# A change to a kernel

A Trainium2 kernel in raw Bass. Each change is traced through the code before it is run; then its result is given, and at the end why.

## The inputs

The reference program's inputs, by name, type and shape:

~~~text
x: float32 [4, 1024, 512]
itok_B_0_15: int32 [4]
itok_B_0_7: int32 [4]
condB_tauraws: float32 [4]
cond_256: float32 [4, 128]
condB_bn2: float32 [4]
cond_1024: float32 [4, 512]
L0_cond_fc1_w: float32 [2048, 512]
L0_cond_fc1_b: float32 [2048]
L0_cond_fc2_w: float32 [384, 2048]
L0_cond_fc2_b: float32 [384]
L0_cond_experts_w: float32 [16, 128, 2048]
L0_cond_experts_b: float32 [16, 128]
L1_cond_weight: float32 [8, 512, 512]
L1_cond_bias: float32 [8, 512]
L2_cond_tau_ctx: float32 []
L2_cond_Wg: float32 [512, 1024]
L2_cond_bg: float32 [512]
L2_cond_Wn1: float32 [128, 512]
L2_cond_bn1: float32 [128]
L2_cond_Wsoma: float32 [512, 512]
L2_cond_bsoma: float32 [512]
L2_cond_Wtemp: float32 [512, 512]
L2_cond_btemp: float32 [512]
L2_cond_Wout: float32 [512, 512]
L2_cond_gamma: float32 [512]
L2_cond_beta: float32 [512]
L3_cond_weight: float32 [16, 512, 512]
L3_cond_bias: float32 [16, 512]
~~~

## The kernel

This version passes the check below. Parts that the changes do not touch are left out, as marked.

~~~python
import numpy as np
import concourse.bass as bass
from concourse import mybir
from contextlib import ExitStack
F32 = mybir.dt.float32
F32R = mybir.dt.float32r
I32 = mybir.dt.int32
ALU = mybir.AluOpType
ACT = mybir.ActivationFunctionType
AX = mybir.AxisListType
P = 128
B, SEQ, DIM = 4, 1024, 512
HID, EXPERTS, SUBJECTS = 2048, 16, 8
TAUS = 4
TOK = 512
HALVES = SEQ // TOK
NT = B * HALVES
KC = DIM // P
HC = HID // P
SH = KC - 1
KIB = 1024
SMALL = dict(fc1_b=HC, fc2_b=KC - 1, taus=1 + TAUS, blend=KC * TAUS, wn2=TAUS, bn1=1, bn2=1, bg=KC, bsoma=KC,
             btemp=KC, gamma=KC, beta=KC)
def build(nc, x, tok16, tok8, small, fc1_w, fc2_w, exp_w, exp_b, l1_w, l1_b, wg, wn1, wsoma, wtemp, wout,
          l3_w, l3_b, out):
    x2_dram = nc.dram_tensor("x2_dram", [NT, P, KC, TOK], F32, kind="Internal").ap()
    mod_dram = nc.dram_tensor("mod_dram", [NT, TAUS, TOK], F32, kind="Internal").ap()
    ctx = ExitStack()
    with ctx:
        base = (nc.sbuf_base + 63) // 64 * 64
        constants_at = [base + 204 * KIB]
        def place(name, kib, shape, dt=F32):
            return nc.alloc_sbuf_tensor_at(name, [P] + shape, dt, offset=base + int(kib * KIB))
        def const(name, n, dt=F32):
            at = constants_at[0]
            constants_at[0] += (4 * n + 31) // 32 * 32
            assert constants_at[0] <= nc.sbuf_usable_end
            return nc.alloc_sbuf_tensor_at(name, [P, n], dt, offset=at)
        def sem(name):
            return ctx.enter_context(nc.semaphore(name))
        NB = KC + SH + 1
        CHUNK_KIB = 2 * NB * P * 4 // KIB
# ... lines 43 to 48 left out
        EARLY = 8
# ... lines 50 to 93 left out
        ones = const("ones", P)
        ident = const("ident", P)
        bank = [ctx.enter_context(nc.psum_tensor(f"bank{i}", [P, TOK], F32)) for i in range(8)]
        acc = bank[0:KC]
        RING_A = bank[KC:8]
        s_idx = sem("s_idx")
        s_small = sem("s_small")
        s_pick = sem("s_pick")
        s_st = [sem(f"s_st{s}") for s in range(2)]
        s_early = [sem(f"s_early{s}") for s in range(EARLY)]
        s_sthi = sem("s_sthi")
        s_stlo = sem("s_stlo")
        s_cen = sem("s_cen")
        s_xld = [sem(f"s_xld{s}") for s in range(2)]
        s_x0 = [sem(f"s_x0{c}") for c in range(KC)]
        s_xhi = sem("s_xhi")
        s_xlo = sem("s_xlo")
        s_fc1 = sem("s_fc1")
        s_gelu = sem("s_gelu")
        s_hhi = sem("s_hhi")
        s_hlo = sem("s_hlo")
        s_fc2 = sem("s_fc2")
        s_x1 = sem("s_x1")
        s_x1hi = sem("s_x1hi")
        s_x1lo = sem("s_x1lo")
        s_x2 = sem("s_x2")
        s_x2st = sem("s_x2st")
        s_xt = [[sem(f"s_xt{s}{c}") for c in range(KC)] for s in range(3)]
        s_l3w = sem("s_l3w")
        s_w3hi = sem("s_w3hi")
        s_w3lo = sem("s_w3lo")
        s_cst = sem("s_cst")
        s_chain = sem("s_chain")
        s_exp = sem("s_exp")
        s_id = sem("s_id")
        s_pe = {k: sem("s_pe_" + k) for k in
                ("L1", "N1", "SO", "MO", "WG", "TE", "OU", "SS", "RB", "L3")}
        s_x2free = sem("s_x2free")
        s_x2hi = sem("s_x2hi")
        s_x2lo = sem("s_x2lo")
        s_ctx = sem("s_ctx")
        s_ctxl = sem("s_ctxl")
        s_ctxhi = sem("s_ctxhi")
        s_ctxlo = sem("s_ctxlo")
        s_h1 = sem("s_h1")
        s_soma = sem("s_soma")
        s_mod = sem("s_mod")
        s_mst = sem("s_mst")
        s_mld = sem("s_mld")
        s_wgt = sem("s_wgt")
        s_gated = sem("s_gated")
        s_drive = sem("s_drive")
        s_trace = sem("s_trace")
        s_tracel = sem("s_tracel")
        s_blend0 = sem("s_blend0")
        s_blend = sem("s_blend")
        s_temphi = sem("s_temphi")
        s_templo = sem("s_templo")
        s_gate = sem("s_gate")
        s_spk = sem("s_spk")
        s_spkhi = sem("s_spkhi")
        s_spklo = sem("s_spklo")
        s_o = sem("s_o")
        s_sq = sem("s_sq")
        s_ssq = sem("s_ssq")
        s_std = sem("s_std")
        s_rstd = sem("s_rstd")
        s_diag = sem("s_diag")
        s_z = sem("s_z")
        s_x3 = sem("s_x3")
        s_x3hi = sem("s_x3hi")
        s_x3lo = sem("s_x3lo")
        s_y = sem("s_y")
        s_out = [sem(f"s_out{c}") for c in range(KC)]
        class Waits:
            def __init__(self, eng):
                self.eng, self.seen = eng, {}
            def __call__(self, s, value):
                if value > self.seen.get(s.name, 0):
                    self.seen[s.name] = value
                    self.eng.wait_ge(s, value)
        UNITS = NT * HC
        CONST_UNIT = HC + 10
        L1_UNIT = 5
        SPLIT_UNIT = HC - KC - 1
        STAGES = []
        def stage_weights(parts, hi, lo, unit, free=None, center=False):
            STAGES.append((parts, hi, lo, unit, free, center))
            return len(STAGES)
        def blocks(n):
            return lambda st: st[:, :].rearrange("p (c n) -> p c n", n=P)[:, n[0]:n[1], :]
        def whole(st):
            return st[:, :]
        fc1_staged, fc2_staged, exp_staged, l1_staged = {}, {}, {}, {}
        for j in range(HC + 2):
            if j < HC:
                fc1_staged[j] = stage_weights([(blocks((0, KC)), lambda e, s, j=j: fc1_w[j])],
                                              wa[:, j, 0, 0:KC, :], wa[:, j, 1, 0:KC, :], max(j - 3, -1))
            if j >= 2:
                fc2_staged[j - 2] = stage_weights(
                    [(blocks((0, SH)), lambda e, s, j=j - 2: fc2_w[j]),
                     (blocks((SH, KC)), lambda e, s, j=j - 2: exp_w[bass.ds(e[0], 1), :, j:j + 1, :]
                      .rearrange("e p a n -> p (e a) n"))],
                    wa[:, j - 2, 0, KC:NB, :], wa[:, j - 2, 1, KC:NB, :], j - 2)
        for b in range(B):
            if b:
                for q in range(0, HC, KC):
                    t = HALVES * b - 1
                    n = stage_weights([(blocks((0, KC)), lambda e, s, b=b, q=q:
                                        exp_w[bass.ds(e[b], 1), :, q:q + KC, :].rearrange("e p a n -> p (e a) n"))],
                                      wa[:, q:q + KC, 0, NB - 1, :], wa[:, q:q + KC, 1, NB - 1, :],
                                      HC * t + q + KC + 3, (s_fc2, HC * t + q + KC))
                    for j in range(q, q + KC):
                        exp_staged[b, j] = n
            for c in range(KC):
                l1_staged[b] = stage_weights(
                    [(whole, lambda e, s, b=b, c=c: l1_w[bass.ds(s[b], 1), :, c:c + 1, :]
                      .rearrange("e p c n -> p (e c n)"))],
                    l1_hl[:, c, 0, :], l1_hl[:, c, 1, :],
                    HALVES * HC * b + L1_UNIT + KC + c if b else HC + c // 2,
                    (s_pe["L1"], KC * HALVES * b) if b else (s_stlo, EARLY))
        b_staged = {}
        for name, dram, hl, kib, n_in in (("WG", wg, wg_hl, 32, 2 * KC), ("N1", wn1, wn1_hl, 64, 1),
                                          ("SO", wsoma, wsoma_hl, 96, KC), ("TE", wtemp, wtemp_hl, 184, KC),
                                          ("OU", wout, wout_hl, 112, KC)):
            for c in range(n_in):
                chunk = kib // CHUNK_KIB + c // 2
                src = lambda e, s, d=dram, c=c: d[:, c, :]
                if name == "N1":
                    hi, lo = [hl[:, a, :, :].rearrange("p c n -> p (c n)") for a in range(2)]
                    src = lambda e, s, d=dram: d.rearrange("p c n -> p (c n)")
                else:
                    hi, lo = hl[:, c, 0, :], hl[:, c, 1, :]
                unit, free = UNITS - HC + chunk + 3, (s_fc2, UNITS - HC + chunk + 1)
                if name == "SO" and c >= 2:
                    unit = UNITS + 1
                if name == "TE":
                    free = (s_pe["L1"], KC * NT)
                if name in ("TE", "OU"):
                    unit = UNITS + 2 + (c if name == "TE" else KC + c) // 2
                b_staged[name, c] = stage_weights([(whole, src)], hi, lo, unit, free, center=name == "OU")
            b_staged[name] = b_staged[name, n_in - 1]
        def stage_of(n):
            return stage_early[n] if n < EARLY else stage[n % 2]
        staged_count, loaded = [0, 0], []
        for n, entry in enumerate(STAGES):
            if n < EARLY:
                loaded.append((s_early[n], 16 * len(entry[0])))
            else:
                staged_count[n % 2] += 16 * len(entry[0])
                loaded.append((s_st[n % 2], staged_count[n % 2]))
        centered = [n for n, entry in enumerate(STAGES) if entry[5]]
        split_behind = {}
        for n, entry in enumerate(STAGES):
            split_behind.setdefault(entry[3], []).append(n)
        assert [n for u in sorted(split_behind) for n in split_behind[u]] == list(range(len(STAGES)))
        CHUNKS = dict(L1=KC, N1=1, SO=KC, MO=1, WG=KC, TE=KC, OU=KC, SS=1, RB=1, L3=KC)
        LAG = dict(N1=0, MO=0, WG=0, SO=0, TE=1, OU=1, SS=1, RB=1, L3=2)
        READ = dict(L1=s_x2, N1=s_h1, SO=s_soma, MO=s_mod, WG=s_gated, TE=s_spk, SS=s_std, RB=s_z, L3=s_y)
        def chunk_read(k, i, m):
            if k == "fc1":
                return s_hlo, i + 1
            if k == "fc2":
                return s_x1, KC * i + m + 1
            if k == "OU":
                return (s_ssq, SH * i + m) if m else (s_sq, KC * i + 1)
            return READ[k], KC * (i + 1) if k == "RB" else CHUNKS[k] * i + m + 1
        def blended(q):
            n, d = divmod(q, TAUS)
            return (s_blend, (TAUS - 1) * n + d) if d else (s_blend0, n + 1)
        LAG.update(X2H=-1, X2L=-1, CTXH=0, CTX=0, WX=0, WGa=0, WGb=0, WGc=0, BL=0, TEMPH=0, TEMPL=0, SPK=1,
                   SPKH=1, SPKL=1, SUMSQ=1, Z=2, X3=2, X3H=2, X3L=2, W3H=2, W3L=2)
        PARTS = dict(CHUNKS, CTX=2, SUMSQ=1)
        def steps(text):
            found = []
            for word in text.split():
                name, _, parts = word.partition(".")
                k, _, i = name.partition("@")
                parts = [int(m) for m in parts] or range(PARTS.get(k, KC))
                found += [(k, int(i) if i else LAG[k], m) for m in parts]
            return found
        def behind(texts):
            return {UNITS - 5 + n: steps(text) for n, text in enumerate(texts)}
        def rounds(usual, early, first, other):
            had = set(first).union(*early.values())
            order = list(first)
            for r in range(1, NT + 2):
                for k, lag, m in steps(other.get(r, usual)):
                    step = k, r - lag, m
                    if 0 <= r - lag < NT and step not in had:
                        order.append(step)
                        had.add(step)
            return order
        LAST = NT - 1
        PE_A = behind(["", "", "N1@0", "MO@0 WG@0.0", "WG@0.1", "WG@0.2", "WG@0.3"])
        PE_ORDER = rounds(
            "N1 WX.0 MO TE WG OU L3 SS SO.01 RB SO.23",
            PE_A, steps(f"""L1@{LAST} SO@0
                            N1@1 WX@1.0 MO@1 WX@1.12 TE@0 WG@1 OU@0 SO@1.01 SS@0 SO@1.23 RB@0
                            N1@2 WX@2.0 MO@2 WX@2.12"""),
            {NT: "TE L3.01 OU L3.2 SS L3.3 RB"})
        ACT_A = behind(["X2H@0.01", "X2H@0.23 CTXH@0.01", "CTXH@0.23 N1@0", "MO@0 WG@0.0 BL@0.0", "W3H@0",
                        f"WG@0.1 X1H@{LAST} ST:SO@0.23 WG@0.2 BL@0.1 WG@0.3"])
        ACT_ORDER = rounds(
            """N1 TEMPH@1.3 MO CTXH.01 TE.0 CTXH.23 TE.1 WG.0 TE.2 BL.0 TE.3 SPKH.01 W3H WG.1 SPKH.23 WG.2
               BL.1 WG.3 X3H OU BL.2 SS SO.0 BL.3 SO.1 TEMPH.01 X2H SO.23 TEMPH.2""",
            ACT_A, steps("""BL@0.2 ST:TE@0.01 SO@0.01 X2H@1 N1@1 BL@0.3 SO@0.23 MO@1 ST:TE@0.23 TEMPH@0
                            CTXH@1 ST:OU@0.01 TE@0 ST:OU@0.23 SPKH@0"""),
            {1: """WG.0 BL.0 WG.123 OU.01 BL.1 OU.23 SO.01 BL.2 SS X2H SO.23 N1@-1 TEMPH.01 BL.3 TEMPH.2""",
             NT: "TEMPH@1.3 W3H TE.01 X3H TE.23 SPKH OU SS"})
        V_A = behind(["X2L@0.01", "X2L@0.23 CTX@0.0", "CTX@0.1", "WGa@0.0", "WGb@0.0 WGc@0.0 W3L@0",
                      f"X1@{LAST} X1L@{LAST} ST:SO@0.23 WG@0.1"])
        V_ORDER = rounds(
            """Z X3 CTX SPK.01 WGa.0 SPK.2 WGb.0 WGc.0 SPK.3 SPKL W3L WG.1 X3L WGa.2 SUMSQ WGb.2 WGc.2 L3 SS
               WGa.3 WGb.3 X2L WGc.3 TEMPL""",
            V_A, steps(f"""WGa@0.2 L1@{LAST}.01 WGb@0.2 WGc@0.2 L1@{LAST}.23 X2L@1 ST:TE@0.01 WG@0.3
                           ST:TE@0.23 TEMPL@0 CTX@1 CEN:OU@0.01 ST:OU@0.01 SPK@0.01 CEN:OU@0.2 SPK@0.2
                           CEN:OU@0.3 SPK@0.3 ST:OU@0.23 SPKL@0"""),
            {1: "WG.01 SUMSQ WGa.2 SS WGb.2 X2L WGc.2 WG.3 TEMPL",
             NT: "Z X3 SPK.01 W3L X3L SPK.23 SPKL L3.01 SUMSQ L3.2 SS L3.3",
             NT + 1: "Z.0 X3.0 Z.1 X3L.0 X3.1 Z.2 X3L.1 X3.2 Z.3 X3L.2 X3.3 X3L.3 L3"})
        bank_of, before, holder = {}, {}, [None] * 8
        def take(key, n):
            bank_of[key], before[key], holder[n] = bank[n], holder[n], key
        ring = []
        for u in range(UNITS + 2):
            t, j = divmod(u, HC)
            if u < UNITS:
                ring.append(("fc1", u, 0))
            if 0 < t < NT and L1_UNIT <= j < L1_UNIT + KC:
                ring.append(("L1", t - 1, j - L1_UNIT))
            ring += PE_A.get(u, [])
        for n, key in enumerate(ring):
            take(key, KC + n % KC)
        for n in range(KC):
            holder[n] = ("fc2", NT - 1, n)
        waiting = list(range(KC)) + [KC + (len(ring) + q) % KC for q in range(KC)]
        begun = set()
        for k, i, m in PE_ORDER:
            key = ("WG" if k == "WX" else k, i, m)
            if key in bank_of:
                begun.discard(key)
                n = holder.index(key)
            else:
                def late(n):
                    if holder[n][0] == "WG" and holder[n][2] == KC - 1:
                        return (k in ("L3", "SS", "SO", "RB") or
                                i in (1, 2) and (k == "N1" or key[0] == "WG" and m == 0))
                    return holder[n] in begun or k in ("N1", "WX", "MO", "TE") and holder[n][0] == "RB"
                n = next(n for n in waiting if not late(n))
                take(key, n)
                if k == "WX":
                    begun.add(key)
            waiting.remove(n)
            waiting.append(n)
        block = ctx.enter_context(nc.Block())
        @block.sync
        def _(eng):
            wait = Waits(eng)
            def load_part(n, part):
                columns_of, source = STAGES[n][0][part]
                eng.dma_start(columns_of(stage_of(n)), source(expert, subject)).then_inc(loaded[n][0], 16)
            def load_stage(n):
                wait(s_stlo, n - 1)
                for part in range(len(STAGES[n][0])):
                    load_part(n, part)
            expert = subject = None
            eng.dma_start(idx[0:1, 0:B], tok16).then_inc(s_idx, 16)
            eng.dma_start(idx[0:1, B:2 * B], tok8).then_inc(s_idx, 16)
            load_part(0, 0)
            for c in range(KC):
                eng.dma_start(x_raw[0][:, c, :], x[0, :, c, :]).then_inc(s_x0[c], 16)
            load_part(1, 0)
            load_part(2, 0)
            wait(s_idx, 32)
            expert = [nc.sync.value_load(idx[0:1, b:b + 1], min_val=0, max_val=EXPERTS - 1) for b in range(B)]
            subject = [nc.sync.value_load(idx[0:1, B + b:B + b + 1], min_val=0, max_val=SUBJECTS - 1)
                       for b in range(B)]
            for n in range(3, EARLY + 2):
                for part in range(len(STAGES[n][0])):
                    load_part(n, part)
            def load_x(t):
                if t >= 2:
                    wait(s_x2st, 16 * (t - 1))
                eng.dma_start(x_raw[t % 2][:, :, :], x[t]).then_inc(s_xld[t % 2], 16)
            def store_x2(t):
                wait(s_x2, KC * (t + 1))
                eng.dma_start(x2_dram[t], x_raw[t % 2][:, :, :]).then_inc(s_x2st, 16)
            def load_xt_part(i, c):
                eng.dma_start(xt[i % 3][:, c, :], x2_dram[i, :, c, :]).then_inc(s_xt[i % 3][c], 16)
            def load_xt(i):
                if i == 0:
                    wait(s_x2st, 16 * (NT - 1))
                elif i == 1:
                    wait(s_pe["L1"], KC * NT)
                else:
                    wait(s_x2st, 16 * NT)
                for c in range(KC):
                    load_xt_part(i, c)
            def load_l3w(b):
                if b:
                    wait(s_pe["L3"], KC * HALVES * b)
                else:
                    wait(s_fc2, UNITS - HC + 2)
                eng.dma_start(l3w_raw[:, :, 1, :], l3_w[bass.ds(expert[b], 1), :, :, :]
                              .rearrange("e p c n -> p (e c) n")).then_inc(s_l3w, 16)
            transfers = [(STAGES[n - 2][3], lambda n=n: load_stage(n)) for n in range(EARLY + 2, len(STAGES))]
            transfers.append((3, lambda: load_x(1)))
            for t in range(NT - 1):
                done = HC * (t + 1) + L1_UNIT + KC
                transfers.append((done, lambda t=t: store_x2(t)))
                if t + 2 < NT:
                    transfers.append((done + 0.5, lambda t=t: load_x(t + 2)))
            transfers.append((UNITS - HC + L1_UNIT + KC + 0.5, lambda: load_xt(0)))
            transfers.append((UNITS - HC + L1_UNIT + KC + 0.6, lambda: load_l3w(0)))
            transfers.append((UNITS + 1, lambda: load_xt(1)))
            transfers.append((UNITS + 1.5, lambda: store_x2(NT - 1)))
            transfers.append((UNITS + 2.5, lambda: load_xt(2)))
            for _, transfer in sorted(transfers, key=lambda v: v[0]):
                transfer()
            for r in range(NT + 2):
                i = r - LAG["L3"]
                if i < 0:
                    continue
                if i % HALVES == HALVES - 1 and i + 1 < NT:
                    load_l3w((i + 1) // HALVES)
                for c in range(KC):
                    wait(s_y, KC * i + c + 1)
                    eng.dma_start(out[i, :, c, :], xt[i % 3][:, c, :]).then_inc(s_out[c], 16)
                    if c and i + 3 < NT:
                        wait(s_out[c - 1], 16 * (i + 1))
                        load_xt_part(i + 3, c - 1)
                if i + 3 < NT:
                    wait(s_out[KC - 1], 16 * (i + 1))
                    load_xt_part(i + 3, KC - 1)
            for c in range(KC):
                wait(s_out[c], 16 * NT)
            wait(s_x2st, 16 * NT)
        @block.gpsimd
        def _(eng):
            wait = Waits(eng)
            eng.dma_start(small_sb[:, :], small).then_inc(s_small, 16)
            eng.memset(ident[:, :], 0.0).then_inc(s_id, 1)
            wait(s_id, 1)
            eng.affine_select(out=ident[:, :], in_=ident[:, :], compare_op=ALU.not_equal, fill=1.0, base=0,
                              pattern=[[-1, P]], channel_multiplier=1).then_inc(s_id, 1)
            wait(s_idx, 32)
            expert = [nc.gpsimd.value_load(idx[0:1, b:b + 1], min_val=0, max_val=EXPERTS - 1) for b in range(B)]
            subject = [nc.gpsimd.value_load(idx[0:1, B + b:B + b + 1], min_val=0, max_val=SUBJECTS - 1)
                       for b in range(B)]
            for b in range(B):
                eng.dma_start(exp_b_sb[:, b:b + 1], exp_b[bass.ds(expert[b], 1), :].rearrange("e p -> p e")
                              ).then_inc(s_pick, 16)
                eng.dma_start(l1_b_sb[:, b * KC:(b + 1) * KC],
                              l1_b[bass.ds(subject[b], 1), :, :].rearrange("e p c -> p (e c)")
                              ).then_inc(s_pick, 16)
                eng.dma_start(l3_b_sb[:, b * KC:(b + 1) * KC],
                              l3_b[bass.ds(expert[b], 1), :, :].rearrange("e p c -> p (e c)")
                              ).then_inc(s_pick, 16)
            for i in range(NT):
                wait(s_mod, i + 1)
                eng.dma_start(mod_dram[i], mod_row[0:TAUS, :]).then_inc(s_mst, 16)
                wait(s_mst, 16 * (i + 1))
                if i:
                    wait(s_drive, KC * TAUS * i)
                else:
                    wait(s_fc2, UNITS - HC + 10)
                eng.dma_start(mod_t[:, :, :], mod_dram[i:i + 1, :, :].to_broadcast([P, TAUS, TOK])
                              ).then_inc(s_mld, 16)
        @block.scalar
        def _(eng):
            wait = Waits(eng)
            def stage_hi(n):
                parts, hi, _, _, free, center = STAGES[n]
                wait(*loaded[n])
                if center:
                    wait(s_cen, 3 * (centered.index(n) + 1))
                if free:
                    wait(*free)
                src = stage_of(n)[:, :]
                if len(hi.shape) == 3:
                    src = src.rearrange("p (c n) -> p c n", n=P)
                eng.activation(hi, src, ACT.Copy).then_inc(s_sthi, 1)
            def x_hi(t, c):
                if t:
                    wait(s_xld[t % 2], 16 * ((t + 1) // 2))
                else:
                    wait(s_x0[c], 16)
                if t >= 2:
                    wait(s_pe["L1"], KC * (t - 1))
                eng.activation(x_hl[t % 2][:, 0, c, :], x_raw[t % 2][:, c, :], ACT.Copy).then_inc(s_xhi, 1)
            def x1_hi(t, c):
                wait(s_x1, KC * t + c + 1)
                wait(s_fc1, HC * (t + 1))
                eng.activation(x_hl[t % 2][:, 0, c, :], x_raw[t % 2][:, c, :], ACT.Copy).then_inc(s_x1hi, 1)
            def x2_hi(i, c):
                wait(s_xt[i % 3][c], 16 * (i // 3 + 1))
                if i and c < SH:
                    wait(s_x2free, SH * (i - 1) + c + 1)
                elif i:
                    wait(s_pe["SO"], KC * i)
                else:
                    wait(s_fc2, UNITS - HC + 4)
                eng.activation(x2_hl[:, 0, c, :], xt[i % 3][:, c, :], ACT.Copy).then_inc(s_x2hi, 1)
            def step(k, i, m):
                if k == "X2H":
                    return x2_hi(i, m)
                if k == "X1H":
                    return x1_hi(i, m)
                if k.startswith("ST:"):
                    return stage_hi(b_staged[k[3:], m] - 1)
                n = CHUNKS.get(k, KC) * i + m
                if k in CHUNKS:
                    ps = bank_of[k, i, m]
                    wait(s_pe[k], n + 1)
                if k == "SS":
                    if i:
                        wait(s_rstd, i)
                    eng.activation(std[:, :], ps[:, 0:TOK // P], ACT.Sqrt, bias=eps_sb[:, 0:1],
                                   scale=1.0 / DIM).then_inc(s_std, 1)
# ... lines 514 to 522 left out
                elif k == "N1":
# ... lines 524 to 527 left out
                    if i > 2:
                        wait(s_pe["L3"], KC * (i - 2))
                    eng.activation(h1[:, :], ps[:, :], ACT.Gelu, bias=bn1_sb[:, 0:1]).then_inc(s_h1, 1)
                elif k == "MO":
                    eng.activation(mod_row[0:TAUS, :], ps[0:TAUS, :], ACT.Tanh, bias=bn2_sb[0:TAUS, 0:1],
                                   scale=0.5).then_inc(s_mod, 1)
                elif k == "WG":
                    eng.activation(ps[:, :], ps[:, :], ACT.Tanh, bias=bg_sb[:, m:m + 1],
                                   scale=0.5).then_inc(s_wgt, 1)
                elif k == "TEMPH":
                    wait(s_x2st, 16 * NT)
                    wait(*blended(TAUS * n + TAUS - 1))
                    if i:
                        wait(s_pe["OU"], KC * i)
                    eng.activation(ts_hi[:, m, :], temporal[:, m, :], ACT.Copy).then_inc(s_temphi, 1)
                elif k == "TE":
                    eng.activation(ps[:, :], ps[:, :], ACT.Tanh, bias=btemp_sb[:, m:m + 1],
                                   scale=0.5).then_inc(s_gate, 1)
                elif k == "SPKH":
                    wait(s_spk, n + 1)
                    wait(s_pe["TE"], KC * (i + 1))
                    eng.activation(ts_hi[:, m, :], soma[:, m, :], ACT.Copy).then_inc(s_spkhi, 1)
                elif k == "SO":
                    if i:
                        wait(s_pe["OU"], KC * i)
                    eng.activation(soma[:, m, :], ps[:, :], ACT.Gelu,
                                   bias=bsoma_sb[:, m:m + 1]).then_inc(s_soma, 1)
                elif k == "OU":
                    wait(s_pe["WG"], KC * min(i + 2, NT))
                    eng.activation(o_sb[:, m, :], ps[:, :], ACT.Copy).then_inc(s_o, 1)
                    wait(s_o, n + 1)
                    if m == 0 and i:
                        wait(s_pe["SS"], i)
                    eng.activation(sumsq[:, :] if m == 0 else ps[:, :], ps[:, :], ACT.Square).then_inc(s_sq, 1)
                elif k == "BL":
                    wait(s_trace, TAUS * n + 1)
                    if i:
                        wait(s_pe["TE"], KC * i)
                    eng.activation(temporal[:, m, :], drive[TAUS * n % 2][:, :], ACT.Identity,
                                   scale=blend_sb[:, TAUS * m:TAUS * m + 1]).then_inc(s_blend0, 1)
                elif k == "W3H":
                    if i % HALVES == 0:
                        wait(s_l3w, 16 * (i // HALVES + 1))
                        eng.activation(l3w_hl[:, m, 0, :], l3w_raw[:, m, 1, :], ACT.Copy).then_inc(s_w3hi, 1)
                elif k == "X3H":
                    wait(s_x3, n + 1)
                    wait(s_pe["WG"], KC * min(i + 3, NT))
                    if i:
                        wait(s_pe["L3"], KC * i)
                    eng.activation(x3_hi[m][:, :], xt[i % 3][:, m, :], ACT.Copy).then_inc(s_x3hi, 1)
            stage_hi(0)
# ... lines 579 to 609 left out
        def _(eng):
            wait = Waits(eng)
            def split_product(ps, w_hi, w_lo, x_hi, x_lo, first, last):
                eng.matmul(ps, w_hi, x_hi, start=first, stop=False)
                eng.matmul(ps, w_hi, x_lo, start=False, stop=False)
                return eng.matmul(ps, w_lo, x_hi, start=False, stop=last)
            def bank_free(key):
                if before[key]:
                    wait(*chunk_read(*before[key]))
            def fc1(u):
                t, j = divmod(u, HC)
                wait(s_stlo, fc1_staged[j])
                bank_free(("fc1", u, 0))
                for c in range(KC):
                    wait(s_xlo, KC * t + c + 1)
                    mm = split_product(bank_of["fc1", u, 0][:, :], wa[:, j, 0, c, :], wa[:, j, 1, c, :],
                                       x_hl[t % 2][:, 0, c, :], x_hl[t % 2][:, 1, c, :], c == 0, c == KC - 1)
                mm.then_inc(s_fc1, 1)
            def fc2(u):
                t, j = divmod(u, HC)
                wait(s_hlo, u + 1)
                b = t // HALVES
                wait(s_stlo, exp_staged[b, j] if b else fc2_staged[j])
                for m in range(KC):
                    if j == 0 and t:
                        wait(s_x1, KC * (t - 1) + m + 1)
                    mm = split_product(acc[m][:, :], wa[:, j, 0, KC + m, :], wa[:, j, 1, KC + m, :],
                                       h_hl[u % 2][:, 0, :], h_hl[u % 2][:, 1, :], j == 0, j == HC - 1)
                mm.then_inc(s_fc2, 1)
            def l1(t, m):
                bank_free(("L1", t, m))
                ps = bank_of["L1", t, m]
                wait(s_stlo, l1_staged[t // HALVES])
                wait(s_x1lo, KC * (t + 1))
                for c in range(KC):
                    mm = split_product(ps[:, :], l1_hl[:, c, 0, m * P:(m + 1) * P],
                                       l1_hl[:, c, 1, m * P:(m + 1) * P], x_hl[t % 2][:, 0, c, :],
                                       x_hl[t % 2][:, 1, c, :], c == 0, c == KC - 1)
                mm.then_inc(s_pe["L1"], 1)
            def split_terms(k, i, m, cs):
                n_in = 2 * KC if k == "WG" else KC
                for c in cs:
                    if k == "N1":
                        w_hi, w_lo = wn1_hl[:, 0, c, :], wn1_hl[:, 1, c, :]
                    else:
                        w_hl = dict(WG=wg_hl, SO=wsoma_hl, TE=wtemp_hl, OU=wout_hl, L3=l3w_hl)[k]
                        w_hi, w_lo = w_hl[:, c, 0, m * P:(m + 1) * P], w_hl[:, c, 1, m * P:(m + 1) * P]
                    if k == "TE":
                        wait(s_templo, KC * i + c + 1)
                        v_hi, v_lo = ts_hi[:, c, :], temporal_lo[:, c, :]
                    elif k == "OU":
                        wait(s_spklo, KC * i + c + 1)
                        v_hi, v_lo = ts_hi[:, c, :], spikes_lo[:, c, :]
                    elif k == "L3":
                        wait(s_x3lo, KC * i + c + 1)
                        v_hi, v_lo = x3_hi[c][:, :], x3_lo[c][:, :]
# ... lines 666 to 674 left out
            def step(k, i, m):
# ... lines 676 to 682 left out
                if k == "WG" and ("WX", i, m) in PE_ORDER:
                    split_terms(k, i, m, range(KC, 2 * KC)).then_inc(s_pe[k], 1)
                    return
                if k == "L3":
                    wait(s_w3lo, KC * (b + 1))
                if k == "L3" and i == NT - 1:
                    if m == 0:
                        for a in range(KC):
# ... lines 691 to 717 left out
                elif k == "MO":
                    wait(s_h1, i + 1)
                    eng.matmul(ps[0:TAUS, :], wn2_sb, h1[:, :], start=True, stop=True).then_inc(s_pe[k], 1)
                elif k == "SS":
                    wait(s_cst, 1)
                    wait(s_ssq, SH * (i + 1))
# ... lines 724 to 726 left out
                    mm.then_inc(s_pe[k], 1)
                elif k == "RB":
                    for q in range(TOK // P):
                        wait(s_diag, (TOK // P) * i + q + 1)
                        mm = eng.matmul(ps[:, q * P:(q + 1) * P], ones[:, :], diag[:, q, :],
                                        start=True, stop=True)
                    mm.then_inc(s_pe[k], 1)
                elif k == "L3":
                    split_terms(k, i, m, range(KC)).then_inc(s_pe[k], 1)
            for u in range(UNITS + 2):
# ... lines 737 to 748 left out
        def _(eng):
            wait = Waits(eng)
            def low_part(lo, raw, hi):
                return eng.tensor_tensor(lo, raw, hi.bitcast(F32), ALU.subtract)
            def stage_lo(n):
                _, hi, lo, _, _, _ = STAGES[n]
                st = stage_of(n)
                src = st[:, :]
                if len(lo.shape) == 3:
                    src = src.rearrange("p (c n) -> p c n", n=P)
                wait(s_sthi, n + 1)
                low_part(lo, src, hi).then_inc(s_stlo, 1)
            def center_stage(n):
                st, q = stage_of(n), 3 * centered.index(n)
                wait(*loaded[n])
                eng.tensor_reduce(wout_mean[:, :], st[:, :], AX.X, ALU.add).then_inc(s_cen, 1)
                wait(s_cen, q + 1)
                eng.tensor_scalar(wout_mean[:, :], wout_mean[:, :], 1.0 / DIM, None, ALU.mult).then_inc(s_cen, 1)
                wait(s_cen, q + 2)
                eng.tensor_scalar(st[:, :], st[:, :], wout_mean[:, 0:1], 0.5, ALU.subtract, ALU.mult
                                  ).then_inc(s_cen, 1)
                wait(s_cen, q + 3)
            def x_lo(t, c):
                wait(s_xhi, KC * t + c + 1)
                low_part(x_hl[t % 2][:, 1, c, :], x_raw[t % 2][:, c, :], x_hl[t % 2][:, 0, c, :]
                         ).then_inc(s_xlo, 1)
            def x1_lo(t, c):
                wait(s_x1hi, KC * t + c + 1)
                low_part(x_hl[t % 2][:, 1, c, :], x_raw[t % 2][:, c, :], x_hl[t % 2][:, 0, c, :]
                         ).then_inc(s_x1lo, 1)
            def x1_of(t, m):
                wait(s_fc2, HC * (t + 1))
                bias = fc2_b_sb[:, m:m + 1] if m < SH else exp_b_sb[:, t // HALVES:t // HALVES + 1]
                xr = x_raw[t % 2][:, m, :]
                eng.scalar_tensor_tensor(xr, acc[m][:, :], bias, xr, ALU.add, ALU.add).then_inc(s_x1, 1)
            def x2_of(t, m):
                ps = bank_of["L1", t, m]
                wait(s_pe["L1"], KC * t + m + 1)
                b = t // HALVES
                xr = x_raw[t % 2][:, m, :]
                eng.scalar_tensor_tensor(xr, ps[:, :], l1_b_sb[:, b * KC + m:b * KC + m + 1], xr, ALU.add, ALU.add
                                         ).then_inc(s_x2, 1)
            def x2_lo(i, c):
                wait(s_x2hi, KC * i + c + 1)
                low_part(x2_hl[:, 1, c, :], xt[i % 3][:, c, :], x2_hl[:, 0, c, :]).then_inc(s_x2lo, 1)
# ... lines 794 to 800 left out
                def link(ins):
                    links[0] += 1
                    ins.then_inc(s_chain, 1)
                    wait(s_chain, links[0])
# ... lines 805 to 817 left out
            def step(k, i, m):
# ... lines 819 to 832 left out
                elif k == "X2L":
                    x2_lo(i, m)
                elif k == "SS":
                    wait(s_std, i + 1)
                    eng.reciprocal(rstd[:, :], std[:, :]).then_inc(s_rstd, 1)
                    wait(s_rstd, i + 1)
                    wait(s_id, 2)
                    if i:
                        wait(s_pe["L3"], KC * i)
                    for q in range(TOK // P):
                        eng.tensor_scalar(diag[:, q, :], ident[:, :], rstd[:, q:q + 1], None, ALU.mult
                                          ).then_inc(s_diag, 1)
                elif k == "Z":
                    wait(s_pe["RB"], i + 1)
                    wait(s_o, n + 1)
                    eng.scalar_tensor_tensor(o_sb[:, m, :], o_sb[:, m, :], gamma_sb[:, m:m + 1],
                                             bank_of["RB", i, 0][:, :], ALU.mult, ALU.mult).then_inc(s_z, 1)
                elif k == "X3":
                    wait(s_z, n + 1)
                    eng.scalar_tensor_tensor(xi[:, m, :], o_sb[:, m, :], beta_sb[:, m:m + 1], xi[:, m, :],
                                             ALU.add, ALU.add).then_inc(s_x3, 1)
                elif k == "X3L":
                    wait(s_x3hi, n + 1)
                    if m == KC - 1:
                        wait(s_mst, 16 * min(i + 3, NT))
                    low_part(x3_lo[m][:, :], xi[:, m, :], x3_hi[m][:, :]).then_inc(s_x3lo, 1)
                elif k == "W3L":
                    if i % HALVES == 0:
                        wait(s_w3hi, KC * b + m + 1)
                        low_part(l3w_hl[:, m, 1, :], l3w_raw[:, m, 1, :], l3w_hl[:, m, 0, :]).then_inc(s_w3lo, 1)
                elif k == "CTX":
                    def context_of(c):
                        start = 0.0
                        if not first_half:
                            wait(s_ctxl, KC * (i // HALVES) + c + 1)
                            start = ctx_last[:, c:c + 1]
                        wait(s_xt[i % 3][c], 16 * (i // 3 + 1))
                        eng.tensor_tensor_scan(ctx_raw[:, c, :], alpha[:, 0:1].to_broadcast([P, TOK]),
                                               xi[:, c, :], start, ALU.mult, ALU.add).then_inc(s_ctx, 1)
                    def keep_last(c):
                        if first_half:
                            wait(s_ctx, KC * i + c + 1)
                            eng.tensor_copy(ctx_last[:, c:c + 1], ctx_raw[:, c, TOK - 1:TOK]).then_inc(s_ctxl, 1)
                    def context_lo(c):
                        wait(s_ctxl, KC * (i // HALVES) + c + 1)
                        wait(s_ctxhi, KC * i + c + 1)
                        low_part(ctx_lo[:, c, :], ctx_raw[:, c, :], ctx_hi[:, c, :]).then_inc(s_ctxlo, 1)
# ... lines 880 to 883 left out
                    if i > 2:
                        wait(s_pe["L3"], KC * (i - 2))
                    for half in (context_of, keep_last, context_lo):
                        half(2 * m)
                        half(2 * m + 1)
                elif k == "SPK":
                    wait(s_gate, n + 1)
                    wait(s_soma, n + 1)
                    eng.scalar_tensor_tensor(soma[:, m, :], bank_of["TE", i, m][:, :], 1.0, soma[:, m, :],
                                             ALU.add, ALU.mult).then_inc(s_spk, 1)
                elif k == "SPKL":
                    wait(s_spkhi, n + 1)
                    low_part(spikes_lo[:, m, :], soma[:, m, :], ts_hi[:, m, :]).then_inc(s_spklo, 1)
                elif k[:2] == "WG":
                    c = m
                    def gated_of():
                        wait(s_wgt, n + 1)
                        if n:
                            wait(s_drive, TAUS * n)
                        else:
                            wait(s_fc2, UNITS - HC + 12)
                        eng.scalar_tensor_tensor(gated[:, :], bank_of["WG", i, c][:, :], 1.0, xi[:, c, :],
                                                 ALU.add, ALU.mult).then_inc(s_gated, 1)
                        wait(s_gated, n + 1)
                        wait(s_mld, 16 * (i + 1))
                    def drive_of(d):
                        q = TAUS * n + d
                        if q >= 2:
                            wait(*blended(q - 2))
                        if d == 2 and first_half:
                            wait(s_tracel, TAUS * KC * (i // HALVES) + TAUS * c + 1)
                        eng.scalar_tensor_tensor(drive[q % 2][:, :], mod_t[:, d, :], 2.0, gated[:, :],
                                                 ALU.add, ALU.mult).then_inc(s_drive, 1)
                    def trace_of(d):
                        q = TAUS * n + d
                        wait(s_drive, q + 1)
                        start = 0.0
                        if not first_half:
                            wait(s_tracel, TAUS * KC * (i // HALVES) + TAUS * c + d + 1)
                            start = trace_last[:, TAUS * c + d:TAUS * c + d + 1]
                        eng.tensor_tensor_scan(drive[q % 2][:, :], alpha[:, 1 + d:2 + d].to_broadcast([P, TOK]),
                                               drive[q % 2][:, :], start, ALU.mult, ALU.add
                                               ).then_inc(s_trace, 1)
                    def blend_of(d):
                        q = TAUS * n + d
                        wait(s_trace, q + 1)
                        tr, te = drive[q % 2], temporal[:, c, :]
                        if first_half:
                            eng.tensor_copy(trace_last[:, TAUS * c + d:TAUS * c + d + 1],
                                            tr[:, TOK - 1:TOK]).then_inc(s_tracel, 1)
                        if d:
                            wait(*blended(q - 1))
                            eng.scalar_tensor_tensor(te, tr[:, :], blend_sb[:, TAUS * c + d:TAUS * c + d + 1],
                                                     te, ALU.mult, ALU.add).then_inc(s_blend, 1)
# ... lines 938 to 949 left out
                    if k in ("WG", "WGc"):
                        trace_of(3)
                        blend_of(2)
                        blend_of(3)
                elif k == "SUMSQ":
                    for m in range(KC):
                        n = KC * i + m
# ... lines 957 to 959 left out
                        if m:
                            eng.tensor_tensor(sumsq[:, :], bank_of["OU", i, m][:, :], sumsq[:, :], ALU.add
                                              ).then_inc(s_ssq, 1)
                elif k == "TEMPL":
                    wait(s_temphi, n + 1)
                    low_part(temporal_lo[:, m, :], temporal[:, m, :], ts_hi[:, m, :]).then_inc(s_templo, 1)
                elif k == "L3":
                    wait(s_pe["L3"], n + 1)
                    eng.scalar_tensor_tensor(xi[:, m, :], bank_of[k, i, m][:, :],
                                             l3_b_sb[:, b * KC + m:b * KC + m + 1], xi[:, m, :],
# ... lines 970 to 1006 left out
def kernel(x, itok_B_0_15, itok_B_0_7, condB_tauraws, cond_256, condB_bn2, cond_1024, L0_cond_fc1_w,
# ... lines 1008 to 1013 left out
    def a(v):
        return np.asarray(v)
    def stationary(w):
        o, i = w.shape
        return w.T.reshape(i // P, P, o).transpose(1, 0, 2)
    def columns(v):
        return v.reshape(-1, P).T
# ... lines 1021 to 1055 left out
    for name, v in data.items():
        arrays["in_" + name] = np.ascontiguousarray(v)
        args.append(nc.dram_tensor("in_" + name, v.shape, mybir.dt.from_np(v.dtype), kind="ExternalInput").ap())
    args.append(nc.dram_tensor("out", [NT, P, KC, TOK], F32, kind="ExternalOutput").ap())
# ... lines 1060 to 1064 left out
~~~

## The check

Each version is built for the chip and then run in the instruction-level simulator with its race detector on. The run must end, and the outputs must be finite and agree with the reference within bounds. A version can fail by a data race, a semaphore race, a deadlock, NaN or inf, wrong values, a read of memory that it has not written, or a refusal by the build. The simulator fills memory that was never written with NaN and refuses most reads of bytes that still belong to an earlier tile.

## Change 1, to the kernel above

~~~diff
--- before.py
+++ after.py
@@ -291,7 +291,7 @@
             PE_A, steps(f"""L1@{LAST} SO@0
                             N1@1 WX@1.0 MO@1 WX@1.12 TE@0 WG@1 OU@0 SO@1.01 SS@0 SO@1.23 RB@0
                             N1@2 WX@2.0 MO@2 WX@2.12"""),
-            {NT: "TE L3.01 OU L3.2 SS L3.3 RB"})
+            {NT: "TE L3.0 OU L3.1 SS L3.2 RB L3.3"})
         ACT_A = behind(["X2H@0.01", "X2H@0.23 CTXH@0.01", "CTXH@0.23 N1@0", "MO@0 WG@0.0 BL@0.0", "W3H@0",
                         f"WG@0.1 X1H@{LAST} ST:SO@0.23 WG@0.2 BL@0.1 WG@0.3"])
         ACT_ORDER = rounds(
@@ -300,7 +300,7 @@
             ACT_A, steps("""BL@0.2 ST:TE@0.01 SO@0.01 X2H@1 N1@1 BL@0.3 SO@0.23 MO@1 ST:TE@0.23 TEMPH@0
                             CTXH@1 ST:OU@0.01 TE@0 ST:OU@0.23 SPKH@0"""),
             {1: """WG.0 BL.0 WG.123 OU.01 BL.1 OU.23 SO.01 BL.2 SS X2H SO.23 N1@-1 TEMPH.01 BL.3 TEMPH.2""",
-             NT: "TEMPH@1.3 W3H TE.01 X3H TE.23 SPKH OU SS"})
+             NT: "TEMPH@1.3 W3H TE.0 X3H.01 TE.1 X3H.23 TE.23 SPKH OU SS"})
         V_A = behind(["X2L@0.01", "X2L@0.23 CTX@0.0", "CTX@0.1", "WGa@0.0", "WGb@0.0 WGc@0.0 W3L@0",
                       f"X1@{LAST} X1L@{LAST} ST:SO@0.23 WG@0.1"])
         V_ORDER = rounds(
@@ -310,7 +310,7 @@
                            ST:TE@0.23 TEMPL@0 CTX@1 CEN:OU@0.01 ST:OU@0.01 SPK@0.01 CEN:OU@0.2 SPK@0.2
                            CEN:OU@0.3 SPK@0.3 ST:OU@0.23 SPKL@0"""),
             {1: "WG.01 SUMSQ WGa.2 SS WGb.2 X2L WGc.2 WG.3 TEMPL",
-             NT: "Z X3 SPK.01 W3L X3L SPK.23 SPKL L3.01 SUMSQ L3.2 SS L3.3",
+             NT: "Z X3 W3L X3L.01 SPK.01 X3L.23 SPK.23 SPKL L3.0 SUMSQ L3.1 SS L3.2 Z@1.0 X3@1.0 Z@1.1 L3.3",
              NT + 1: "Z.0 X3.0 Z.1 X3L.0 X3.1 Z.2 X3L.1 X3.2 Z.3 X3L.2 X3.3 X3L.3 L3"})
         bank_of, before, holder = {}, {}, [None] * 8
         def take(key, n):
~~~

### Trace

1. Hunk 1, `PE_ORDER`, round `NT` = 8: with `LAG` L3=2 and TE=OU=SS=RB=1, this round handles L3 of tile 6 and TE, OU, SS, RB of tile 7. The text goes from `TE L3.01 OU L3.2 SS L3.3 RB` to `TE L3.0 OU L3.1 SS L3.2 RB L3.3`; it alters PSUM bank picks and the order of `s_pe["L3"]` against `s_pe["RB"]`.
Hunk 2, `ACT_ORDER`, round 8: X3H of tile 6 moves between the TE steps of tile 7 (`x3_hi`, `s_x3hi`, `s_gate`).
Hunk 3, `V_ORDER`, round 8: X3L moves ahead of SPK, the L3 adds of tile 6 shift, and `Z@1.0 X3@1.0 Z@1.1` (tile 7) come before `L3.3` (`o_sb`, `xt`, `s_z`, `s_x3`).

2. Do the added names give legal steps? `Z@1.0` has lag 1, so i = 8-1 = 7, and Z, X3 write `o_sb[:, 0, :]` and `xi[:, 0, :]` of tile 7. In round 9 (lag 2) the same keys are in `had` and are dropped, so none runs twice. `s_z` counts 29 for Z(7,0), and X3(7,0) waits `s_z` ≥ 4*7+0+1 = 29. The order of counts on the Vector queue holds: Z of tile 6 has given 28 already.

3. Bank picks: can `next(n for n in waiting if not late(n))` come up empty? All eight banks stay in `waiting`. In round 8 every WG pair has been completed, so `begun` is empty by then; `late` refuses L3, SS and RB only the bank last held by WG.3. Each new holder gets a `bank_free` wait through `before`. Nothing to stop the build is visible here; where PE's `step` applies that wait is in left-out lines.

4. Hunk 2 by numbers. X3H(6,0) waits `s_x3` ≥ 25, `s_pe["WG"]` ≥ 32 and `s_pe["L3"]` ≥ 24. Vector runs `Z X3` first, giving `s_x3` up to 28. WG of tile 7 is in round 7 on PE, and 24 L3 groups belong to tiles 0 to 5. X3H.01 follows TE.0, whose input comes from PE's TE group. Could Vector's X3L.01 before SPK.01 block TE? X3L(6,0) waits `s_x3hi` ≥ 25, delivered after ACT's TE.0; TE.0 waits on PE and `s_templo`, and TEMPL of tile 7 is at the end of round 7. X3L.3 adds `s_mst` ≥ 128, from the last mod store. No cycle in this part.

5. Hunk 1 against Vector's SS. PE's RB(7) begins with `wait(s_diag, (TOK // P) * i + q + 1)`: 4*7+0+1 = 29. Who raises `s_diag` to 29? Vector's SS(7), in the loop of `eng.tensor_scalar(diag[:, q, :], ...)`. Ahead of that loop stands `if i: wait(s_pe["L3"], KC * i)`, here 4*7 = 28.

6. How many `s_pe["L3"]` increments has PE issued before RB(7)? Tiles 0 to 5 give 24. Round 8 issues L3.0, L3.1, L3.2 of tile 6 ahead of RB: 27. The 28th belongs to L3(6,3), which now sits behind RB on PE. The branch `i == NT - 1` concerns tile 7 only; tile 6 goes through `split_terms(k, i, m, range(KC)).then_inc(s_pe[k], 1)`, one increment per chunk. Could a tile 7 chunk supply it? Those come in round 9, later still on PE.

7. Could the wait be skipped? `Waits` drops a wait only if `seen` holds at least that value. Before SS(7) Vector's largest L3 wait is for L3(6,1): n+1 = 26. So 28 is really emitted.

8. A middle trip shows the difference. In the usual order, `L3 SS SO.01 RB` puts all four L3 chunks before RB, so for round 4 SS(3) waits 12 = tiles 0 to 2, all ahead. The old round 8 put `L3.3` ahead of `RB` too: 28 reached, then diag.

9. The cycle: PE waits in RB(7) for `s_diag` 29; Vector waits in SS(7) for `s_pe["L3"]` 28; PE would issue L3(6,3) only after RB(7). The Trainium skill says MATMULs start and complete in program order, so L3.3 cannot slip by. No other printed engine increments either semaphore.

10. A further look at hunk 3: Z(7,0) waits `s_pe["RB"]` ≥ 8 before L3.3, which would agree with PE's new order, but it is never reached.

11. Weighing: the cycle is certain on every schedule. The left-out placement of `x3_lo` leaves a small chance that moving X3L shows a race earlier; no printed line supports one. The forecast is a hang in round 8, with Vector in SS(7) and PE in RB(7).

Verdict before the run: it deadlocks (chance of passing: 2 in 100).

### Result

The version deadlocked.

~~~text
DeadlockException: Deadlock detected!
simulate(): machine quiescent with 45 timeline(s) still parked — deadlock:
  core 0 I-11806: parked on SemWait { wait: SyncWait { sync_type: semaphore, id: 162, ant_name: Some("s_pe_L3"), wait_mode: sem_ge_imm, wait_value: Some(28), wait_reg: None }, receive_overhead_ns: 7 }
  core 0 I-11859: parked on SemWait { wait: SyncWait { sync_type: semaphore, id: 96, ant_name: Some("barrier_Pool_Activation_PE_DVE_SP_gather"), wait_mode: sem_ge_imm, wait_value: Some(4), wait_reg: None }, receive_overhead_ns: 8 }
  core 0 I-2595: parked on SemWait { wait: SyncWait { sync_type: semaphore, id: 195, ant_name: Some("s_x3"), wait_mode: sem_ge_imm, wait_value: Some(29), wait_reg: None }, receive_overhead_ns: 4 }
  core 0 I-689: parked on SemWait { wait: SyncWait { sync_type: semaphore, id: 198, ant_name: Some("s_y"), wait_mode: sem_ge_imm, wait_value: Some(27), wait_reg: None }, receive_overhead_ns: 0 }
  core 0 I-9115: parked on SemWait { wait: SyncWait { sync_type: semaphore, id: 193, ant_name: Some("s_diag"), wait_mode: sem_ge_imm, wait_value: Some(29), wait_reg: None }, receive_overhead_ns: 29 }
[cut]
~~~

## Trying a fix

Steps 5, 6 and 9 found it: `s_pe_L3` ≥ 28 is Vector's wait in SS(7), `s_diag` ≥ 29 PE's in RB(7). The slip is hunk 1's `RB L3.3`. The L3 wait before the `diag` writes must stay, so L3.3 must precede RB on PE.

~~~diff
--- before.py
+++ after.py
@@ -292,5 +292,5 @@
                             N1@1 WX@1.0 MO@1 WX@1.12 TE@0 WG@1 OU@0 SO@1.01 SS@0 SO@1.23 RB@0
                             N1@2 WX@2.0 MO@2 WX@2.12"""),
-            {NT: "TE L3.0 OU L3.1 SS L3.2 RB L3.3"})
+            {NT: "TE L3.0 OU L3.1 SS L3.23 RB"})
         ACT_A = behind(["X2H@0.01", "X2H@0.23 CTXH@0.01", "CTXH@0.23 N1@0", "MO@0 WG@0.0 BL@0.0", "W3H@0",
                         f"WG@0.1 X1H@{LAST} ST:SO@0.23 WG@0.2 BL@0.1 WG@0.3"])
~~~

L3(6,3) now brings `s_pe["L3"]` to 28 before RB(7). By the printed bank picks it takes the bank of L3(6,0), whose `s_y` 25 Vector gives before SS(7); RB takes OU.0's bank, freed by `s_sq` 29. `Z@1.0 X3@1.0 Z@1.1` then finds RB issued. The remaining risk is a race, hidden by the hang, from the steps behind SS(7) and RB(7), such as `Z@1.0 X3@1.0 Z@1.1`, over left-out buffer overlaps; their printed waits make it small. Chance of passing: 88 in 100.

The patched version passed the check.

The patch cures the fault and keeps most of the change. It gives up RB ahead of L3.3 on PE, while Vector's moved Z and X3 steps stay. The run, made in the simulator and not on a chip, shows the orders of hunks 2 and 3 passing together, not each alone. That the L3 wait before the `diag` writes "must stay" likely rests on a buffer overlap in left-out lines. The `s_y` and `s_sq` waits that the try counts on for the reused banks rest on PE's `bank_free` call, which is in left-out lines too.

## Why change 1 failed

A wait can be met only if the increments that it needs can be issued without anything that its own engine issues after the wait. The Trainium skill names an unsatisfiable set of semaphore waits as a usual cause of a hang. Before the change, `"TE L3.01 OU L3.2 SS L3.3 RB"` protected these lines: every L3 chunk of tile 6 stood ahead of RB. A chip would hang as well, since the cycle is in the kernel's semaphores (not run).

The trace in hindsight. The forecast was right, by the real cause; steps 5, 6 and 9 decided it. Recounted, steps 7 and 8 hold too: `seen` is at 26 when SS is reached, and in the usual order SS(3) waits 12, met by tiles 0 to 2. Step 3 left PE's `bank_free` placement to lines not printed; the build got past the bank picks. The small chance of a race that step 11 left for moving X3L did not come true: the patched version keeps X3L.01 ahead of SPK.01 and passes, outputs compared. It also reaches the `Z@1.0` of step 10, whose wait on RB is met.

To carry over. When steps are reordered on one engine's queue, take each wait that another engine must pass before it feeds one of the steps, and count the increments that can be issued without that step: here SS's `KC * i` wait on L3 needs every L3 chunk of the earlier tile before RB.
